# A change to a kernel

A Trainium2 kernel in raw Bass. Each change is traced through the code before it is run; then its result is given, and at the end why.

## The inputs

From the reference program:

~~~python
kernel_name = 'mk_flamingo_gated_d2_seqx_r8_1b5a06'
~~~

The reference program's inputs, by name, type and shape:

~~~text
x: float32 [8, 128, 512]
ctx_4096: float32 [8, 128, 512]
itok_BxS2_0_2047: int32 [8, 128]
g_xattn: float32 [2]
g_ffn: float32 [2]
L0_ffn_gate: float32 [8, 16]
L0_ffn_kernel: float32 [512, 512]
L0_ffn_bias: float32 [512]
L0_ffn_lora_A: float32 [16, 32, 512]
L0_ffn_lora_B: float32 [16, 512, 32]
L0_ffn_lora_A_shared: float32 [32, 512]
L0_ffn_lora_B_shared: float32 [512, 32]
L1_xattn_Wq: float32 [512, 512]
L1_xattn_Wk: float32 [512, 128]
L1_xattn_Wv: float32 [512, 128]
L1_xattn_Wo: float32 [512, 512]
L1_ffn_W_base: float32 [512, 512]
L1_ffn_b_base: float32 [512]
L1_ffn_W_gate: float32 [8, 512]
L1_ffn_W_thr: float32 [1, 512]
L1_ffn_b_thr: float32 [1]
L1_ffn_A: float32 [8, 16, 512]
L1_ffn_B: float32 [8, 512, 16]
~~~

## The kernel

This version passes the check below. Parts that the changes do not touch are left out, as marked.

~~~python
from contextlib import ExitStack
import concourse.bass as bass
import numpy as np
from concourse import mybir
ALU = mybir.AluOpType
ACT = mybir.ActivationFunctionType
AX = mybir.AxisListType
F32 = mybir.dt.float32
F32R = mybir.dt.float32r
I32 = mybir.dt.int32
P = 128
B = 8
D = 512
KC = D // P
SLOTS = 4
GROUPS = B // SLOTS
NL, R0 = 16, 32
H, G, DH = 32, 8, 16
REP = H // G
E, R1 = 8, 16
ER = E * R1
HGW = ER + E + 2
EPS = 1e-5
ROPE_THETA = 10000.0
BANKS = 8
class PsumRing:
    def __init__(self, setup, loop):
        self.place, self.before, self.count = {}, {}, [0] * BANKS
        last = self.assign(setup, False, [None] * BANKS)
        before = list(self.count)
# ... lines 31 to 48 left out
    def bank(self, name):
        return self.place[name][0]
    def nth(self, name, it):
        b, n, in_loop = self.place[name]
        return it * self.per[b] + n if in_loop else n
def setup_uses():
    u = [("GREP",)] + [("AEFF", c) for c in range(KC)] + [("LBT", c) for c in range(KC)]
    u += [("BEFF", h) for h in range(GROUPS)] + [("WBT", c) for c in range(KC)]
    u += [("AST",), ("BST",)] + [("AGT", c) for c in range(KC)] + [("MBT",)]
    return u
def loop_uses():
    u = [("CT", s) for s in range(SLOTS)]
    u += [("XT0", 0), ("XT0", 1), ("KV", 0), ("SIM", 0), ("XT0", 2), ("SIM", 1), ("XT0", 3), ("SIM", 2), ("SIM", 3),
          ("CTX0", 0), ("CTX0", 1), ("KV", 1), ("CTX0", 2), ("CTX0", 3), ("XT1", 0), ("XT1", 1), ("KV", 2),
          ("AX", 0), ("FFN0", 0), ("XT1", 2), ("FFN0", 1), ("XT1", 3), ("KV", 3), ("AX", 1), ("FFN0", 2), ("XT2", 0),
          ("FFN0", 3), ("XT2", 1), ("Q", 0), ("KT", 0), ("Q", 1), ("QN", 0), ("XT2", 2)]
    for s in range(SLOTS + 1):
        if s:
            u.append(("MT", s - 1))
        if s == 1:
            u.append(("XT2", 3))
        if s >= 3:
            u.append(("XT3", s - 3))
        if s >= 2:
            u += [("UT", s - 2, 0), ("UT", s - 2, 1)]
        if s < SLOTS:
            u += [("QT", s, gp) for gp in range(G // 2)]
        if 2 <= s < SLOTS:
            u.append(("CNT", s - 2))
        for g in range(G):
            if s:
                u.append(("S2", s - 1, g))
            if s < SLOTS:
                u.append(("S1", s, g))
            if s == SLOTS and g == 1:
                u.append(("CNT", s - 2))
            if s >= 2 and g == (5 if s == SLOTS else 2):
                u.append(("WO", s - 2))
            if s and g == 5:
                u.append(("PV", s - 1, 0))
        if s + 2 < SLOTS:
            u.append(("Q", s + 2))
        if s == 3:
            u += [("HG", 0), ("BASE", 0)]
        if s + 1 < SLOTS:
            u += [("KT", s + 1), ("QN", s + 1)]
        if s == SLOTS:
            u.append(("HG", 1))
        if s:
            u.append(("PV", s - 1, 1))
    u += [("XT3", 2), ("UT", 3, 0), ("UT", 3, 1), ("BASE", 1), ("HWT", 0), ("HWT", 1), ("CNT", 3), ("HG", 2),
          ("WO", 3), ("BASE", 2), ("XT3", 3), ("FREE", 0), ("FREE", 1), ("HG", 3), ("BASE", 3),
          ("HWT", 2), ("HWT", 3), ("FREE", 2), ("FREE", 3)]
    return u
HT_ORDER = ([("XT1", 0), ("XT1", 1), ("XT1", 2), ("XT1", 3), ("XT2", 0), ("XT2", 1), ("XT2", 2), ("XT2", 3)]
            + [("CNT", 0), ("XT3", 0), ("CNT", 1), ("XT3", 1), ("CNT", 2), ("XT3", 2), ("CNT", 3), ("XT3", 3)])
HT_SIDE = {("XT1", 0): 0, ("XT1", 1): 1, ("XT1", 2): 0, ("XT1", 3): 1, ("XT2", 0): 0, ("XT2", 1): 1, ("XT2", 2): 1,
           ("XT2", 3): 1, ("CNT", 0): 0, ("CNT", 1): 0, ("CNT", 2): 0, ("XT3", 0): 1, ("XT3", 1): 1, ("XT3", 2): 0,
           ("CNT", 3): 1, ("XT3", 3): 0}
XB3_ORDER = (1, 2, 0, 3)
GATE_STEPS = 10
MAX_ROW = 96
def build(nc, x, ctx, pos, g_xattn, g_ffn, gate, w0, bias0, lora_a, lora_b, lora_as, lora_bs,
          wq, wk, wv, wo, w_base, b_base, w_gate, w_thr, b_thr, moe_a, moe_b, out):
    ring = PsumRing(setup_uses(), loop_uses())
    with ExitStack() as stack:
        def sb(name, shape, dt=F32):
            return stack.enter_context(nc.sbuf_tensor(name, [P] + shape, dt))
        def sem(name):
            return stack.enter_context(nc.semaphore(name))
        stack.enter_context(nc.allow_non_contiguous_dma(reason="small tables and LoRA factors"))
        ident = sb("ident", [P])
        mask_r = sb("mask_r", [R0])
        mask_g = sb("mask_g", [2])
# ... lines 123 to 149 left out
        X = sb("X", [SLOTS, D])
        XB = sb("XB", [SLOTS, D])
        C = sb("C", [SLOTS, D])
        V1 = sb("V1", [SLOTS, G, 32])
        KO = sb("KO", [SLOTS, G * DH])
        XN = sb("XN", [2, D])
        HT = sb("HT", [2, KC, 2, P], F32R)
        KT1 = sb("KT1", [2, 2, G * DH])
        KS = sb("KS", [G // 2, 2, 2, 32])
        QN = sb("QN", [2, REP * P], F32R)
        sel_q = sb("sel_q", [G // 2, 6, 32], F32R)
        PR = sb("PR", [SLOTS, P])
        QT = sb("QT", [2, G // 2, REP * P], F32R)
        KBD = sb("KBD", [2, G // 2, 2, P], F32R)
        NM = sb("NM", [REP, G])
        NMHL = sb("NMHL", [REP, 2 * G])
        PT = sb("PT", [G, REP * P])
        CU = sb("CU", [2, REP * P])
        RS = sb("RS", [2, REP, REP])
        AXT = sb("AXT", [2, 2, P], F32R)
        HWT = sb("HWT", [2, 2, P], F32R)
# ... lines 171 to 181 left out
        QO = XB[:, 1]
# ... lines 183 to 193 left out
        psum = [stack.enter_context(nc.psum_tensor(f"bank{n}", [P, 512], F32)) for n in range(BANKS)]
        filled = [sem(f"filled{n}") for n in range(BANKS)]
# ... lines 196 to 214 left out
        ht_hi, ht_lo, acat_hi, acat_lo, braw_ready, bcat_hi, bcat_lo, axt_hi, axt_lo, xb_ready = (
            sem(n) for n in ("ht_hi", "ht_lo", "acat_hi", "acat_lo", "braw_ready", "bcat_hi", "bcat_lo", "axt_hi",
                             "axt_lo", "xb_ready"))
        (k_prod, ko_ready, v_ready, ks_hi, ks_lo, kbd_ready, q_prod, qo_ready, qn_hi, qn_lo, qt_done,
         max1_done, nm_hi, nm_lo, max_rows, max_copied, exp1_done, cu_by_act, cu_by_dve, rs_ready, cn_ready) = (
             sem(n) for n in (
                 "k_prod", "ko_ready", "v_ready", "ks_hi", "ks_lo", "kbd_ready", "q_prod", "qo_ready", "qn_hi",
                 "qn_lo", "qt_done", "max1_done", "nm_hi", "nm_lo", "max_rows", "max_copied", "exp1_done",
                 "cu_by_act", "cu_by_dve", "rs_ready", "cn_ready"))
        hg_ready, base_done, gate_args, gate_exp, gate_step, hw_ready, hwt_hi, hwt_lo, xb3_ready = (
            sem(n) for n in ("hg_ready", "base_done", "gate_args", "gate_exp", "gate_step", "hw_ready", "hwt_hi",
                             "hwt_lo", "xb3_ready"))
        def filled_at(name, it=0):
            return filled[ring.bank(name)], ring.nth(name, it) + 1
        def drained(name, it=0):
            step, s = name[0], (name[1] if len(name) > 1 else 0)
            return {
                "GREP": lambda: (gate_rep_done, 1),
                "LBT": lambda: (lbt_done, s + 1),
                "AEFF": lambda: (aeff_done, s + 1),
                "BEFF": lambda: (beff_done, s + 1),
                "AST": lambda: (ast_lo, 1),
                "BST": lambda: (braw_shared, 2),
                "AGT": lambda: (agt_lo, s + 1),
                "MBT": lambda: (mbt_lo, 1),
                "WBT": lambda: (wb_lo, s + 1),
                "CT": lambda: (ct_ready, slot_n(s, it)),
                "XT0": lambda: (xt0_ready, slot_n(s, it)),
                "SIM": lambda: (exp0_done, slot_n(s, it)),
                "CTX0": lambda: (resid_done, ln_n(0, s, it)),
                "KV": lambda: (v_ready, slot_n(s, it)),
                "XT1": lambda: (ht_lo, ht_n(name, it)),
                "AX": lambda: (axt_lo, pair_n(s, it)),
                "FFN0": lambda: (resid_done, ln_n(1, s, it)),
                "XT2": lambda: (ht_lo, ht_n(name, it)),
                "Q": lambda: (q_prod, 2 * slot_n(s, it)),
                "KT": lambda: (kbd_ready, 2 * slot_n(s, it)),
                "QN": lambda: (qn_lo, slot_n(s, it)),
                "QT": lambda: (qt_done, it * (G // 2) * SLOTS + (G // 2 * s + name[2] + 1)),
                "MT": lambda: (max_rows, slot_n(s, it)),
                "S1": lambda: (max1_done, it * G * SLOTS + (G * s + name[2] + 1)),
                "S2": lambda: (exp1_done, it * G * SLOTS + (G * s + name[2] + 1)),
                "PV": lambda: (cu_by_dve if name[2] else cu_by_act, slot_n(s, it)),
                "UT": lambda: (cn_ready, it * 2 * SLOTS + (2 * s + name[2] + 1)),
                "CNT": lambda: (ht_lo, ht_n(name, it)),
                "WO": lambda: (resid_done, ln_n(2, s, it)),
                "XT3": lambda: (ht_lo, ht_n(name, it)),
                "HG": lambda: (hg_ready, slot_n(s, it)),
                "BASE": lambda: (resid_done, ln_n(3, s, it)),
                "HWT": lambda: (hwt_lo, slot_n(s, it)),
            }[step]()
        def pair_n(p, it):
            return it * (SLOTS // 2) + (p + 1)
        def ln_n(layer, s, it):
            return it * 4 * SLOTS + (layer * SLOTS + s + 1)
        def ht_n(name, it):
            return it * len(HT_ORDER) + (HT_ORDER.index(name) + 1)
        def xb3_n(s, it):
            return it * SLOTS + (XB3_ORDER.index(s) + 1)
        def slot_n(s, it):
            return it * SLOTS + (s + 1)
        block = stack.enter_context(nc.Block())
        @block.sync
        def _(sp):
# ... lines 279 to 305 left out
            sp.wait_ge(wo_lo, 1)
            for s in range(SLOTS):
                sp.dma_start(C[:, s], ctx[s]).then_inc(ctx_in[s], 16)
            def copy_max_rows(it):
                rows = slice(MAX_ROW, MAX_ROW + 2 * G)
                for s in range(SLOTS):
                    sp.wait_ge(max_rows, slot_n(s, it))
                    sp.dma_start(QT[rows, s % 2, 1:G // 2].bitcast(F32), QT[rows, s % 2, 0:1].bitcast(F32).to_broadcast(
                        [2 * G, G // 2 - 1, REP * P])).then_inc(max_copied, 16)
            def store_group(it):
                for s in range(SLOTS):
                    sp.wait_ge(resid_done, ln_n(3, s, it))
                    sp.dma_start(out[it * SLOTS + s], XB[:, s]).then_inc(out_stored[s], 16)
            with sp.Fori(0, GROUPS - 1, 1) as it:
                for s in range(SLOTS):
                    sp.wait_ge(*filled_at(("CTX0", s), it))
                    sp.dma_start(C[:, s], ctx[(it + 1) * SLOTS + s]).then_inc(ctx_in[s], 16)
                copy_max_rows(it)
                for s in XB3_ORDER:
                    sp.wait_ge(xb3_ready, xb3_n(s, it))
                    sp.wait_ge(xn_ready, ln_n(3, s, it))
                    sp.dma_start(X[:, s], x[(it + 1) * SLOTS + s]).then_inc(x_in[s], 16)
                store_group(it)
            copy_max_rows(GROUPS - 1)
            store_group(GROUPS - 1)
            for s in range(SLOTS):
                sp.wait_ge(out_stored[s], 16 * (GROUPS + 1))
        @block.gpsimd
        def _(pool):
# ... lines 335 to 370 left out
            def ln_scale(layer, s, it):
                pool.wait_ge(ln_var, ln_n(layer, s, it))
                pool.tensor_tensor(ve[:, s % 2], mv[:, s % 2, 1:2], eps_t[:], ALU.add).then_inc(ln_eps, 1)
                pool.wait_ge(ln_eps, ln_n(layer, s, it))
                pool.tensor_tensor(rstd[:, s % 2], ve[:, s % 2], half_neg[:], ALU.pow).then_inc(ln_rstd, 1)
# ... lines 376 to 383 left out
            def rotate(dst, a, b, done):
                pool.tensor_tensor(dst[0], a[0], b[1], ALU.add).then_inc(done, 1)
                pool.tensor_tensor(dst[1], a[1], b[0], ALU.add).then_inc(done, 1)
            def k_add(s, it):
                pool.wait_ge(k_prod, 2 * slot_n(s, it))
                a, b = (KT1[:, s % 2, j].rearrange("p (g h d) -> p h g d", g=G, h=2) for j in range(2))
                o = KO[:, s].rearrange("p (g h d) -> p h g d", g=G, h=2)
                rotate([o[:, 0], o[:, 1]], [a[:, 0], a[:, 1]], [b[:, 0], b[:, 1]], ko_ready)
            def k_lo(s, it):
                pool.wait_ge(ks_hi, slot_n(s, it))
                pool.tensor_tensor(KS[:, :, 0, 1], KO[:, s].rearrange("p (g n) -> p g n", n=32), KS[:, :, 0, 0],
                                   ALU.subtract).then_inc(ks_lo, 1)
            def q_add(s, it):
                pool.wait_ge(q_prod, 2 * slot_n(s, it))
                if s:
                    pool.wait_ge(*filled_at(("QN", s - 1), it))
                a, b = (qr[:, j].rearrange("p (g r h d) -> p h g r d", g=G, r=REP, h=2) for j in range(2))
                o = QO.rearrange("p (r g h d) -> p h g r d", g=G, r=REP, h=2)
                rotate([o[:, 0], o[:, 1]], [a[:, 0], a[:, 1]], [b[:, 0], b[:, 1]], qo_ready)
            with pool.Fori(0, GROUPS, 1) as it:
# ... lines 404 to 418 left out
                ln_scale(2, 1, it)
                k_add(3, it)
                ln_scale(2, 2, it)
                ln_scale(2, 3, it)
                k_lo(0, it)
                q_add(0, it)
                for s in range(SLOTS + 1):
                    if s + 1 < SLOTS:
                        q_add(s + 1, it)
                        k_lo(s + 1, it)
                    if s >= 2:
                        ln_scale(3, s - 2, it)
                pool.wait_ge(*filled_at(("QN", SLOTS - 1), it))
                add_bias(1, 1, it)
                add_bias(1, 2, it)
# ... lines 434 to 438 left out
        def _(act):
# ... lines 440 to 450 left out
            def copy(out_ap, in_ap):
                return act.activation(out_ap, in_ap, ACT.Copy)
# ... lines 453 to 479 left out
            def hi_of_transposed(name, it):
                act.wait_ge(*filled_at(name, it))
                copy(HT[:, 0, :, HT_SIDE[name]], psum[ring.bank(name)][:].rearrange("p (c t) -> p c t", c=KC)
                     ).then_inc(ht_hi, 1)
            def exp0(s, it):
                act.wait_ge(max0_ready, slot_n(s, it))
                act.activation(PR[:, s], psum[ring.bank(("SIM", s))][:, 0:P], ACT.Exp, bias=smx[:, s, 0:1],
                               accum_out=smx[:, s, 1:2]).then_inc(exp0_done, 1)
# ... lines 488 to 495 left out
            def b_cat_hi(p, it):
                act.wait_ge(braw_ready, 2 * pair_n(p, it))
                copy(b_cat[:, 0], b_raw[:]).then_inc(bcat_hi, 1)
            def keys_hi(s, it):
                act.wait_ge(ko_ready, 2 * slot_n(s, it))
                if s:
                    act.wait_ge(*filled_at(("KT", s - 1), it))
                copy(KS[:, :, :, 0].bitcast(F32R), KO[:, s].rearrange("p (g n) -> p g n", n=32).unsqueeze(2)
                     .to_broadcast([P, G // 2, 2, 32])).then_inc(ks_hi, 1)
# ... lines 505 to 512 left out
            def key_blocks(s, it):
                act.wait_ge(*filled_at(("KT", s), it))
                for g2 in range(2):
                    act.activation(KBD[:, s % 2, :, g2], psum[ring.bank(("KT", s))][:].rearrange(
                        "p (g t) -> p g t", g=G // 2), ACT.Copy, scale=mask_g[:, g2:g2 + 1]).then_inc(kbd_ready, 1)
            def max_into_queries(s, it):
                act.wait_ge(*filled_at(("MT", s), it))
                copy(QT[MAX_ROW:MAX_ROW + 2 * G, s % 2, 0], psum[ring.bank(("MT", s))][0:2 * G]).then_inc(max_rows, 1)
            def queries_hi(s, it):
                act.wait_ge(*filled_at(("QN", s), it))
                copy(QN[:, 0], psum[ring.bank(("QN", s))][:]).then_inc(qn_hi, 1)
            def experts_to_sbuf(s, it):
                act.wait_ge(*filled_at(("HG", s), it))
                copy(hgs[s // 2][:, s % 2], psum[ring.bank(("HG", s))][:, 0:HGW]).then_inc(hg_ready, 1)
            def gate_exponentials(p, it):
                act.wait_ge(gate_args, 2 * pair_n(p, it))
                act.activation(gt[:, 2 * p:2 * p + 2], gt[:, 2 * p:2 * p + 2], ACT.Exp).then_inc(gate_exp, 1)
            def hi_of_experts(s, it):
                act.wait_ge(*filled_at(("HWT", s), it))
                copy(HWT[:, s % 2, 0], psum[ring.bank(("HWT", s))][:, 0:P]).then_inc(hwt_hi, 1)
            with act.Fori(0, GROUPS, 1) as it:
# ... lines 534 to 560 left out
                hi_of_transposed(("XT2", 0), it)
                hi_of_transposed(("XT2", 1), it)
                key_blocks(0, it)
                queries_hi(0, it)
                hi_of_transposed(("XT2", 2), it)
                for s in range(SLOTS + 1):
                    if s:
                        max_into_queries(s - 1, it)
                    if s == 1:
                        hi_of_transposed(("XT2", 3), it)
                    if s >= 3:
                        hi_of_transposed(("XT3", s - 3), it)
                    if s < SLOTS:
                        for gp in range(G // 2):
                            act.wait_ge(*filled_at(("QT", s, gp), it))
                            copy(QT[:, s % 2, gp], psum[ring.bank(("QT", s, gp))][:]).then_inc(qt_done, 1)
                    if 2 <= s < SLOTS:
                        hi_of_transposed(("CNT", s - 2), it)
                    if s:
                        for g in range(G):
# ... lines 581 to 583 left out
                            if g == 1 and s == SLOTS:
                                hi_of_transposed(("CNT", s - 2), it)
                            if g == 3 and s + 1 < SLOTS:
                                keys_hi(s + 1, it)
                    if s == 0:
                        keys_hi(1, it)
                    if s:
                        act.wait_ge(*filled_at(("PV", s - 1, 0), it))
                        copy(CU[:, 0], psum[ring.bank(("PV", s - 1, 0))][:]).then_inc(cu_by_act, 1)
                    if s == 3:
                        experts_to_sbuf(0, it)
                    if s + 1 < SLOTS:
                        queries_hi(s + 1, it)
                        key_blocks(s + 1, it)
                experts_to_sbuf(1, it)
                hi_of_transposed(("XT3", 2), it)
                gate_exponentials(0, it)
# ... lines 601 to 610 left out
        def _(dve):
            def recip(out_ap, in_ap):
                return dve.reciprocal(out_ap, in_ap)
# ... lines 614 to 618 left out
            def rope(ins):
                step[0] += 1
                ins.then_inc(rope_step, 1)
                dve.wait_ge(rope_step, step[0])
# ... lines 623 to 627 left out
            dve.tensor_reduce(mask_g[MAX_ROW:P], ident[MAX_ROW:P, MAX_ROW:P].rearrange("p (q g) -> p g q", g=2), AX.X,
                              ALU.add).then_inc(masks_made, 1)
            dve.wait_ge(*filled_at(("GREP",)))
            dve.tensor_copy(gate_rep[:].rearrange("p k b -> p (k b)"), psum[ring.bank(("GREP",))][:, 0:KC * B]
                            ).then_inc(gate_rep_done, 1)
            for first, n, scale in ((0, 2, DH ** -0.5), (2, 2, 0.0), (4, 1, DH ** -0.5), (5, 1, 0.0)):
                blocks = ident[:].rearrange("p (g n) -> p g n", n=32).unsqueeze(2).to_broadcast([P, G // 2, n, 32])
                dve.tensor_scalar(sel_q[:, :, first:first + n], blocks, scale, None, ALU.mult).then_inc(masks_made, 1)
            dve.wait_ge(tables_made, 2 + DH // 2)
            dve.wait_ge(pos_in, 16)
            rope(dve.tensor_copy(pos_f[:], pos_i[:]))
# ... lines 639 to 652 left out
            def minus_hi(lo_ap, whole, hi_ap):
                return dve.tensor_tensor(lo_ap, whole, hi_ap.bitcast(F32), ALU.subtract)
# ... lines 655 to 697 left out
            def ln_normalize(layer, s, it):
                dve.wait_ge(ln_rstd, ln_n(layer, s, it))
                if s >= 2:
                    dve.wait_ge(*filled_at((f"XT{layer}", s - 2), it))
                elif layer:
                    dve.wait_ge(*filled_at((f"XT{layer - 1}", s + 2), it))
                dve.tensor_scalar(XN[:, s % 2], X[:, s], mv[:, s % 2, 0:1], rstd[:, s % 2], ALU.subtract,
                                  ALU.mult).then_inc(xn_ready, 1)
            def lo_of_transposed(name, it):
                dve.wait_ge(ht_hi, ht_n(name, it))
                side = HT_SIDE[name]
                minus_hi(HT[:, 1, :, side], psum[ring.bank(name)][:].rearrange("p (c t) -> p c t", c=KC),
                         HT[:, 0, :, side]).then_inc(ht_lo, 1)
# ... lines 711 to 748 left out
            def b_cat_lo(p, it):
                dve.wait_ge(bcat_hi, pair_n(p, it))
                minus_hi(b_cat[:, 1], b_raw[:], b_cat[:, 0]).then_inc(bcat_lo, 1)
# ... lines 752 to 769 left out
            def q_products(s, it):
                dve.wait_ge(*filled_at(("Q", s), it))
                if s:
                    dve.wait_ge(qo_ready, 2 * slot_n(s - 1, it))
                rotate_products(psum[ring.bank(("Q", s))][:], qr[:, 0], qr[:, 1], H, s, it, q_prod)
            def queries_lo(s, it):
                dve.wait_ge(qn_hi, slot_n(s, it))
                minus_hi(QN[:, 1], psum[ring.bank(("QN", s))][:], QN[:, 0]).then_inc(qn_lo, 1)
            def negative_max(s, it):
                dve.wait_ge(max1_done, it * G * SLOTS + G * (s + 1))
                dve.tensor_copy(NMHL[:, :, 0:G].bitcast(F32R), NM[:]).then_inc(nm_hi, 1)
                dve.wait_ge(nm_hi, slot_n(s, it))
                dve.tensor_tensor(NMHL[:, :, G:2 * G], NM[:], NMHL[:, :, 0:G], ALU.subtract).then_inc(nm_lo, 1)
            def attention_rows(s, half, it):
                name = ("UT", s, half)
                n = it * 2 * SLOTS + (2 * s + half + 1)
                dve.wait_ge(*filled_at(name, it))
                u = psum[ring.bank(name)][:].rearrange("p (r j w) -> p r j w", r=REP, j=REP)
                recip(RS[:, half], u[:, :, :, DH]).then_inc(rs_ready, 1)
                dve.wait_ge(rs_ready, n)
                o = cn[:, half * (D // 2):(half + 1) * (D // 2)].rearrange("p (j r d) -> p r j d", j=REP, r=REP)
                dve.tensor_tensor(o, u[:, :, :, 0:DH], RS[:, half].unsqueeze(3).to_broadcast([P, REP, REP, DH]),
                                  ALU.mult).then_inc(cn_ready, 1)
            with dve.Fori(0, GROUPS, 1) as it:
# ... lines 794 to 848 left out
                ln_normalize(2, 2, it)
                q_products(0, it)
                ln_normalize(2, 3, it)
                queries_lo(0, it)
                lo_of_transposed(("XT2", 2), it)
                q_products(1, it)
                for s in range(SLOTS + 1):
                    if s >= 2:
                        attention_rows(s - 2, 0, it)
                        attention_rows(s - 2, 1, it)
                    if s == 1:
                        lo_of_transposed(("XT2", 3), it)
                    if s >= 3:
                        lo_of_transposed(("XT3", s - 3), it)
                    if s >= 2:
# ... lines 864 to 867 left out
                    if s < SLOTS:
                        for g in range(G):
# ... lines 870 to 874 left out
                            dve.tensor_reduce(NM[:, 2 * m:2 * m + 2, 2 * gp:2 * gp + 2],
                                              psum[ring.bank(("S1", s, g))][:].rearrange(
                                                  "p (r g t) -> p r g t", r=2, g=2), AX.X, ALU.max,
                                              negate=True).then_inc(max1_done, 1)
                        negative_max(s, it)
                    if s >= 2:
                        ln_normalize(3, s - 2, it)
                    if s + 1 < SLOTS:
                        queries_lo(s + 1, it)
                    if s:
                        dve.wait_ge(*filled_at(("PV", s - 1, 1), it))
                        dve.tensor_copy(CU[:, 1], psum[ring.bank(("PV", s - 1, 1))][:]).then_inc(cu_by_dve, 1)
                    if s + 2 < SLOTS:
                        q_products(s + 2, it)
                count = [0]
                def gate_op(ins):
                    count[0] += 1
                    ins.then_inc(gate_step, 1)
                    dve.wait_ge(gate_step, it * (SLOTS // 2 * GATE_STEPS) + count[0])
# ... lines 894 to 947 left out
        def _(pe):
# ... lines 949 to 954 left out
            def take(name, it=0, data=lambda it: []):
                before = ring.before[name]
                wait_each(lambda it: ([drained(before, it)] if before is not None else []) + data(it), it)
                return psum[ring.bank(name)]
            def transposes(name, pieces, it=0, data=lambda it: []):
                bank, col = take(name, it, data), 0
                for n, piece in enumerate(pieces):
                    k, m = piece.shape[0], piece.shape[1]
                    last = pe.transpose(bank[0:m, col:col + k], piece, ident[0:k, 0:k])
                    col += k
                last.then_inc(filled[ring.bank(name)], 1)
# ... lines 966 to 1009 left out
            pe.wait_ge(w_kv_in, 32)
            pe.wait_ge(v1_ready, 1)
            pe.wait_ge(max_ones, 1 + G // 2)
            pe.wait_ge(masks_made, 7)
            def contexts(s, it):
                pe.wait_ge(ctx_in[s], 16 * (it + 1))
                transposes(("CT", s), [C[:, s, c * P:(c + 1) * P] for c in range(KC)], it)
            def normalized(layer, s, it):
                pe.wait_ge(xn_ready, ln_n(layer, s, it))
                transposes((f"XT{layer}", s), [XN[:, s % 2, c * P:(c + 1) * P] for c in range(KC)], it)
# ... lines 1020 to 1048 left out
            def queries(s, it):
                side = HT_SIDE[("XT2", s)]
                pe.wait_ge(wq_lo, 1)
                bank = take(("Q", s), it, lambda it: [(ht_lo, ht_n(("XT2", s), it))])
                split_products(bank[:], lambda i, c: HT[:, i, c, side], lambda j, c: wq_s[:, j, c], KC).then_inc(
                    filled[ring.bank(("Q", s))], 1)
            def keys_on_rows(s, it):
                pe.wait_ge(ks_lo, slot_n(s, it))
                transposes(("KT", s), [KS[:, gp].rearrange("p a b n -> p (a b n)") for gp in range(G // 2)], it)
            def queries_to_rows(s, it):
                pe.wait_ge(qo_ready, 2 * slot_n(s, it))
                transposes(("QN", s), [QO[:, r * P:(r + 1) * P] for r in range(REP)], it)
            def queries_on_rows(s, gp, it):
                bank = take(("QT", s, gp), it, lambda it: [(qn_lo, slot_n(s, it))])
                sel = sel_q[:, gp].rearrange("p b n -> p (b n)")
                pe.matmul(bank[:], sel[:, 0:P], QN[:, 0], start=True, stop=False)
                pe.matmul(bank[:], sel[:, 64:64 + P], QN[:, 1], start=False, stop=True).then_inc(
                    filled[ring.bank(("QT", s, gp))], 1)
            def scores_for_max(s, g, it):
                gp, m = g // 2, g % 2
                bank = take(("S1", s, g), it, lambda it: [(kbd_ready, 2 * slot_n(s, it)), drained(("QT", s, gp), it)])
                for r in range(2):
                    col = (2 * m + r) * P
                    mm = pe.matmul(bank[:, r * 2 * P:(r + 1) * 2 * P], QT[:, s % 2, gp, col:col + P],
                                   KBD[:, s % 2, gp].rearrange("p g t -> p (g t)"), start=(r == 0), stop=(r == 1),
                                   skip_group_check=True)
                mm.then_inc(filled[ring.bank(("S1", s, g))], 1)
            def max_on_rows(s, it):
                pe.wait_ge(nm_lo, slot_n(s, it))
                bank = take(("MT", s), it)
                for r in range(REP):
                    mm = pe.transpose(bank[0:2 * G, r * P:(r + 1) * P], NMHL[:, r], ident[:])
                mm.then_inc(filled[ring.bank(("MT", s))], 1)
            def scores_less_max(s, g, it):
                bank = take(("S2", s, g), it, lambda it: [(max_rows, slot_n(s, it)) if g < 2 else
                                                          (max_copied, 16 * slot_n(s, it))])
                pe.matmul(bank[:], KBD[:, s % 2, g // 2, g % 2], QT[:, s % 2, g // 2], start=True, stop=True).then_inc(
                    filled[ring.bank(("S2", s, g))], 1)
            def values(s, half, it):
                bank = take(("PV", s, half), it, lambda it: [
                    (v_ready, slot_n(s, it)), (exp1_done, it * G * SLOTS + (G * s + 4 * (half + 1)))])
                for j in range(4):
                    g = 4 * half + j
                    mm = pe.matmul(bank[32 * j:32 * j + 32], V1[:, s, g], PT[:, g], start=True, stop=True)
                mm.then_inc(filled[ring.bank(("PV", s, half))], 1)
            def values_to_tokens(s, half, it):
                transposes(("UT", s, half), [CU[:, half, r * P:(r + 1) * P] for r in range(REP)], it,
                           lambda it: [(cu_by_dve if half else cu_by_act, slot_n(s, it))])
            def outputs_on_rows(s, it):
                pe.wait_ge(cn_ready, 2 * slot_n(s, it))
                transposes(("CNT", s), [cn[:, c * P:(c + 1) * P] for c in range(KC)], it)
            def attention_out(s, it):
                bank = take(("WO", s), it, lambda it: [(ht_lo, ht_n(("CNT", s), it))])
                side = HT_SIDE[("CNT", s)]
                pe.wait_ge(wo_lo, 1)
                split_products(bank[:], lambda i, c: HT[:, i, c, side], lambda j, c: wo_s[:, j, c], KC).then_inc(
                    filled[ring.bank(("WO", s))], 1)
            def experts_down(s, it):
                side = HT_SIDE[("XT3", s)]
                pe.wait_ge(agt_lo, KC)
                bank = take(("HG", s), it, lambda it: [(ht_lo, ht_n(("XT3", s), it))])
                split_products(bank[:, 0:HGW], lambda i, c: HT[:, i, c, side], lambda j, c: ag_s[:, j, c],
                               KC).then_inc(filled[ring.bank(("HG", s))], 1)
            def base(s, it):
                side = HT_SIDE[("XT3", s)]
                pe.wait_ge(wb_lo, KC)
                split_products(take(("BASE", s), it)[:], lambda i, c: HT[:, i, c, side], lambda j, c: wb_s[:, j, c],
                               KC, last=False)
            def experts_on_rows(s, it):
                pe.wait_ge(hw_ready, slot_n(s, it))
                transposes(("HWT", s), [hgs[s // 2][:, s % 2, 0:ER]], it)
# ... lines 1120 to 1124 left out
            with pe.Fori(0, GROUPS, 1) as it:
# ... lines 1126 to 1154 left out
                normalized(2, 1, it)
                queries(0, it)
                keys_on_rows(0, it)
                queries(1, it)
                queries_to_rows(0, it)
                normalized(2, 2, it)
                for s in range(SLOTS + 1):
                    if s:
                        max_on_rows(s - 1, it)
                    if s == 1:
                        normalized(2, 3, it)
                    if s >= 3:
                        normalized(3, s - 3, it)
                    if s >= 2:
                        values_to_tokens(s - 2, 0, it)
                        values_to_tokens(s - 2, 1, it)
                    if s < SLOTS:
                        for gp in range(G // 2):
                            queries_on_rows(s, gp, it)
                    if 2 <= s < SLOTS:
                        outputs_on_rows(s - 2, it)
                    for g in range(G):
# ... lines 1177 to 1181 left out
                            outputs_on_rows(s - 2, it)
                        if s >= 2 and g == (5 if s == SLOTS else 2):
                            attention_out(s - 2, it)
                        if s and g == 5:
                            values(s - 1, 0, it)
                    if s + 2 < SLOTS:
                        queries(s + 2, it)
                    if s == 3:
                        experts_down(0, it)
                        base(0, it)
                    if s + 1 < SLOTS:
                        keys_on_rows(s + 1, it)
                        queries_to_rows(s + 1, it)
                    if s == SLOTS:
                        experts_down(1, it)
                    if s:
# ... lines 1198 to 1218 left out
_INS = ["x", "ctx_4096", "itok_BxS2_0_2047", "g_xattn", "g_ffn", "L0_ffn_gate", "L0_ffn_kernel", "L0_ffn_bias",
# ... lines 1220 to 1222 left out
def kernel(**inputs):
    import concourse.bacc as bacc
    from concourse.bass_utils import run_bass_kernel_spmd
    nc = bacc.Bacc("TRN2", target_bir_lowering=False, num_devices=1)
    arrays, args = {}, []
    for name in _INS:
        a = np.ascontiguousarray(inputs[name])
        arrays[f"in_{name}"] = a
        args.append(nc.dram_tensor(f"in_{name}", a.shape, mybir.dt.from_np(a.dtype), kind="ExternalInput").ap())
    args.append(nc.dram_tensor("out_0", (B, P, D), F32, kind="ExternalOutput").ap())
    build(nc, *args)
    r = run_bass_kernel_spmd(nc, [arrays], core_ids=[0])
    return r.results[0]["out_0"]
~~~

## The check

Each version is built for the chip and then run in the instruction-level simulator with its race detector on. The run must end, and the outputs must be finite and agree with the reference within bounds. A version can fail by a data race, a semaphore race, a deadlock, NaN or inf, wrong values, a read of memory that it has not written, or a refusal by the build. The simulator fills memory that was never written with NaN and refuses most reads of bytes that still belong to an earlier tile.

## Change 1, to the kernel above

~~~diff
--- before.py
+++ after.py
@@ -61,18 +61,14 @@
     u += [("XT0", 0), ("XT0", 1), ("KV", 0), ("SIM", 0), ("XT0", 2), ("SIM", 1), ("XT0", 3), ("SIM", 2), ("SIM", 3),
           ("CTX0", 0), ("CTX0", 1), ("KV", 1), ("CTX0", 2), ("CTX0", 3), ("XT1", 0), ("XT1", 1), ("KV", 2),
           ("AX", 0), ("FFN0", 0), ("XT1", 2), ("FFN0", 1), ("XT1", 3), ("KV", 3), ("AX", 1), ("FFN0", 2), ("XT2", 0),
-          ("FFN0", 3), ("XT2", 1), ("Q", 0), ("KT", 0), ("Q", 1), ("QN", 0), ("XT2", 2)]
+          ("FFN0", 3), ("XT2", 1), ("Q", 0), ("KT", 0), ("XT2", 2), ("QN", 0), ("Q", 1), ("XT2", 3), ("Q", 2)]
     for s in range(SLOTS + 1):
         if s:
             u.append(("MT", s - 1))
-        if s == 1:
-            u.append(("XT2", 3))
         if s >= 3:
             u.append(("XT3", s - 3))
         if s >= 2:
             u += [("UT", s - 2, 0), ("UT", s - 2, 1)]
-        if s < SLOTS:
-            u += [("QT", s, gp) for gp in range(G // 2)]
         if 2 <= s < SLOTS:
             u.append(("CNT", s - 2))
         for g in range(G):
@@ -84,14 +80,14 @@
                 u.append(("CNT", s - 2))
             if s >= 2 and g == (5 if s == SLOTS else 2):
                 u.append(("WO", s - 2))
+            if g == 4 and s + 1 < SLOTS:
+                u += [("KT", s + 1), ("QN", s + 1)]
             if s and g == 5:
                 u.append(("PV", s - 1, 0))
-        if s + 2 < SLOTS:
-            u.append(("Q", s + 2))
+        if s == 1:
+            u.append(("Q", 3))
         if s == 3:
             u += [("HG", 0), ("BASE", 0)]
-        if s + 1 < SLOTS:
-            u += [("KT", s + 1), ("QN", s + 1)]
         if s == SLOTS:
             u.append(("HG", 1))
         if s:
@@ -102,12 +98,13 @@
     return u
 HT_ORDER = ([("XT1", 0), ("XT1", 1), ("XT1", 2), ("XT1", 3), ("XT2", 0), ("XT2", 1), ("XT2", 2), ("XT2", 3)]
             + [("CNT", 0), ("XT3", 0), ("CNT", 1), ("XT3", 1), ("CNT", 2), ("XT3", 2), ("CNT", 3), ("XT3", 3)])
-HT_SIDE = {("XT1", 0): 0, ("XT1", 1): 1, ("XT1", 2): 0, ("XT1", 3): 1, ("XT2", 0): 0, ("XT2", 1): 1, ("XT2", 2): 1,
+HT_SIDE = {("XT1", 0): 0, ("XT1", 1): 1, ("XT1", 2): 0, ("XT1", 3): 1, ("XT2", 0): 0, ("XT2", 1): 1, ("XT2", 2): 0,
            ("XT2", 3): 1, ("CNT", 0): 0, ("CNT", 1): 0, ("CNT", 2): 0, ("XT3", 0): 1, ("XT3", 1): 1, ("XT3", 2): 0,
            ("CNT", 3): 1, ("XT3", 3): 0}
 XB3_ORDER = (1, 2, 0, 3)
 GATE_STEPS = 10
 MAX_ROW = 96
+QBUF = 3
 def build(nc, x, ctx, pos, g_xattn, g_ffn, gate, w0, bias0, lora_a, lora_b, lora_as, lora_bs,
           wq, wk, wv, wo, w_base, b_base, w_gate, w_thr, b_thr, moe_a, moe_b, out):
     ring = PsumRing(setup_uses(), loop_uses())
@@ -157,9 +154,8 @@
         KT1 = sb("KT1", [2, 2, G * DH])
         KS = sb("KS", [G // 2, 2, 2, 32])
         QN = sb("QN", [2, REP * P], F32R)
-        sel_q = sb("sel_q", [G // 2, 6, 32], F32R)
         PR = sb("PR", [SLOTS, P])
-        QT = sb("QT", [2, G // 2, REP * P], F32R)
+        QT = sb("QT", [QBUF, G // 2, REP * P], F32R)
         KBD = sb("KBD", [2, G // 2, 2, P], F32R)
         NM = sb("NM", [REP, G])
         NMHL = sb("NMHL", [REP, 2 * G])
@@ -215,11 +211,11 @@
         ht_hi, ht_lo, acat_hi, acat_lo, braw_ready, bcat_hi, bcat_lo, axt_hi, axt_lo, xb_ready = (
             sem(n) for n in ("ht_hi", "ht_lo", "acat_hi", "acat_lo", "braw_ready", "bcat_hi", "bcat_lo", "axt_hi",
                              "axt_lo", "xb_ready"))
-        (k_prod, ko_ready, v_ready, ks_hi, ks_lo, kbd_ready, q_prod, qo_ready, qn_hi, qn_lo, qt_done,
+        (k_prod, ko_ready, v_ready, ks_hi, ks_lo, kbd_ready, q_prod, qo_ready, qn_hi, qn_lo, q_spread,
          max1_done, nm_hi, nm_lo, max_rows, max_copied, exp1_done, cu_by_act, cu_by_dve, rs_ready, cn_ready) = (
              sem(n) for n in (
                  "k_prod", "ko_ready", "v_ready", "ks_hi", "ks_lo", "kbd_ready", "q_prod", "qo_ready", "qn_hi",
-                 "qn_lo", "qt_done", "max1_done", "nm_hi", "nm_lo", "max_rows", "max_copied", "exp1_done",
+                 "qn_lo", "q_spread", "max1_done", "nm_hi", "nm_lo", "max_rows", "max_copied", "exp1_done",
                  "cu_by_act", "cu_by_dve", "rs_ready", "cn_ready"))
         hg_ready, base_done, gate_args, gate_exp, gate_step, hw_ready, hwt_hi, hwt_lo, xb3_ready = (
             sem(n) for n in ("hg_ready", "base_done", "gate_args", "gate_exp", "gate_step", "hw_ready", "hwt_hi",
@@ -250,7 +246,6 @@
                 "Q": lambda: (q_prod, 2 * slot_n(s, it)),
                 "KT": lambda: (kbd_ready, 2 * slot_n(s, it)),
                 "QN": lambda: (qn_lo, slot_n(s, it)),
-                "QT": lambda: (qt_done, it * (G // 2) * SLOTS + (G // 2 * s + name[2] + 1)),
                 "MT": lambda: (max_rows, slot_n(s, it)),
                 "S1": lambda: (max1_done, it * G * SLOTS + (G * s + name[2] + 1)),
                 "S2": lambda: (exp1_done, it * G * SLOTS + (G * s + name[2] + 1)),
@@ -306,12 +301,26 @@
             sp.wait_ge(wo_lo, 1)
             for s in range(SLOTS):
                 sp.dma_start(C[:, s], ctx[s]).then_inc(ctx_in[s], 16)
-            def copy_max_rows(it):
+            def spread_queries(s, it):
+                sp.wait_ge(qn_hi, slot_n(s, it))
+                if s == QBUF:
+                    sp.wait_ge(*filled_at(("S2", s - QBUF, G - 1), it))
+                sp.wait_ge(qn_lo, slot_n(s, it))
+                for part in range(3):
+                    sp.dma_start(QT[32 * part:32 * part + 32, s % QBUF].bitcast(F32),
+                                 QN[:, part // 2].bitcast(F32).rearrange("(g n) c -> n g c", n=32)).then_inc(
+                                     q_spread, 16)
+            def copy_max_rows(s, it):
                 rows = slice(MAX_ROW, MAX_ROW + 2 * G)
+                sp.wait_ge(max_rows, slot_n(s, it))
+                sp.dma_start(QT[rows, s % QBUF, 1:G // 2].bitcast(F32), QT[rows, s % QBUF, 0:1].bitcast(F32).to_broadcast(
+                    [2 * G, G // 2 - 1, REP * P])).then_inc(max_copied, 16)
+            def queries_and_max(it):
+                spread_queries(0, it)
                 for s in range(SLOTS):
-                    sp.wait_ge(max_rows, slot_n(s, it))
-                    sp.dma_start(QT[rows, s % 2, 1:G // 2].bitcast(F32), QT[rows, s % 2, 0:1].bitcast(F32).to_broadcast(
-                        [2 * G, G // 2 - 1, REP * P])).then_inc(max_copied, 16)
+                    if s + 1 < SLOTS:
+                        spread_queries(s + 1, it)
+                    copy_max_rows(s, it)
             def store_group(it):
                 for s in range(SLOTS):
                     sp.wait_ge(resid_done, ln_n(3, s, it))
@@ -320,13 +329,13 @@
                 for s in range(SLOTS):
                     sp.wait_ge(*filled_at(("CTX0", s), it))
                     sp.dma_start(C[:, s], ctx[(it + 1) * SLOTS + s]).then_inc(ctx_in[s], 16)
-                copy_max_rows(it)
+                queries_and_max(it)
                 for s in XB3_ORDER:
                     sp.wait_ge(xb3_ready, xb3_n(s, it))
                     sp.wait_ge(xn_ready, ln_n(3, s, it))
                     sp.dma_start(X[:, s], x[(it + 1) * SLOTS + s]).then_inc(x_in[s], 16)
                 store_group(it)
-            copy_max_rows(GROUPS - 1)
+            queries_and_max(GROUPS - 1)
             store_group(GROUPS - 1)
             for s in range(SLOTS):
                 sp.wait_ge(out_stored[s], 16 * (GROUPS + 1))
@@ -419,13 +428,15 @@
                 ln_scale(2, 1, it)
                 k_add(3, it)
                 ln_scale(2, 2, it)
-                ln_scale(2, 3, it)
                 k_lo(0, it)
                 q_add(0, it)
+                ln_scale(2, 3, it)
+                k_lo(1, it)
                 for s in range(SLOTS + 1):
                     if s + 1 < SLOTS:
                         q_add(s + 1, it)
-                        k_lo(s + 1, it)
+                    if s + 2 < SLOTS:
+                        k_lo(s + 2, it)
                     if s >= 2:
                         ln_scale(3, s - 2, it)
                 pool.wait_ge(*filled_at(("QN", SLOTS - 1), it))
@@ -517,7 +528,7 @@
                         "p (g t) -> p g t", g=G // 2), ACT.Copy, scale=mask_g[:, g2:g2 + 1]).then_inc(kbd_ready, 1)
             def max_into_queries(s, it):
                 act.wait_ge(*filled_at(("MT", s), it))
-                copy(QT[MAX_ROW:MAX_ROW + 2 * G, s % 2, 0], psum[ring.bank(("MT", s))][0:2 * G]).then_inc(max_rows, 1)
+                copy(QT[MAX_ROW:MAX_ROW + 2 * G, s % QBUF, 0], psum[ring.bank(("MT", s))][0:2 * G]).then_inc(max_rows, 1)
             def queries_hi(s, it):
                 act.wait_ge(*filled_at(("QN", s), it))
                 copy(QN[:, 0], psum[ring.bank(("QN", s))][:]).then_inc(qn_hi, 1)
@@ -561,19 +572,15 @@
                 hi_of_transposed(("XT2", 0), it)
                 hi_of_transposed(("XT2", 1), it)
                 key_blocks(0, it)
+                hi_of_transposed(("XT2", 2), it)
                 queries_hi(0, it)
-                hi_of_transposed(("XT2", 2), it)
+                hi_of_transposed(("XT2", 3), it)
+                keys_hi(1, it)
                 for s in range(SLOTS + 1):
                     if s:
                         max_into_queries(s - 1, it)
-                    if s == 1:
-                        hi_of_transposed(("XT2", 3), it)
                     if s >= 3:
                         hi_of_transposed(("XT3", s - 3), it)
-                    if s < SLOTS:
-                        for gp in range(G // 2):
-                            act.wait_ge(*filled_at(("QT", s, gp), it))
-                            copy(QT[:, s % 2, gp], psum[ring.bank(("QT", s, gp))][:]).then_inc(qt_done, 1)
                     if 2 <= s < SLOTS:
                         hi_of_transposed(("CNT", s - 2), it)
                     if s:
@@ -584,17 +591,18 @@
                             if g == 1 and s == SLOTS:
                                 hi_of_transposed(("CNT", s - 2), it)
                             if g == 3 and s + 1 < SLOTS:
-                                keys_hi(s + 1, it)
-                    if s == 0:
-                        keys_hi(1, it)
+                                queries_hi(s + 1, it)
+                                key_blocks(s + 1, it)
+                    elif s + 1 < SLOTS:
+                        queries_hi(s + 1, it)
+                        key_blocks(s + 1, it)
+                    if s + 2 < SLOTS:
+                        keys_hi(s + 2, it)
                     if s:
                         act.wait_ge(*filled_at(("PV", s - 1, 0), it))
                         copy(CU[:, 0], psum[ring.bank(("PV", s - 1, 0))][:]).then_inc(cu_by_act, 1)
                     if s == 3:
                         experts_to_sbuf(0, it)
-                    if s + 1 < SLOTS:
-                        queries_hi(s + 1, it)
-                        key_blocks(s + 1, it)
                 experts_to_sbuf(1, it)
                 hi_of_transposed(("XT3", 2), it)
                 gate_exponentials(0, it)
@@ -630,9 +638,8 @@
             dve.wait_ge(*filled_at(("GREP",)))
             dve.tensor_copy(gate_rep[:].rearrange("p k b -> p (k b)"), psum[ring.bank(("GREP",))][:, 0:KC * B]
                             ).then_inc(gate_rep_done, 1)
-            for first, n, scale in ((0, 2, DH ** -0.5), (2, 2, 0.0), (4, 1, DH ** -0.5), (5, 1, 0.0)):
-                blocks = ident[:].rearrange("p (g n) -> p g n", n=32).unsqueeze(2).to_broadcast([P, G // 2, n, 32])
-                dve.tensor_scalar(sel_q[:, :, first:first + n], blocks, scale, None, ALU.mult).then_inc(masks_made, 1)
+            dve.wait_ge(masks_made, 2)
+            dve.tensor_scalar(mask_g[0:MAX_ROW], mask_g[0:MAX_ROW], DH ** -0.5, None, ALU.mult).then_inc(masks_made, 1)
             dve.wait_ge(tables_made, 2 + DH // 2)
             dve.wait_ge(pos_in, 16)
             rope(dve.tensor_copy(pos_f[:], pos_i[:]))
@@ -849,15 +856,15 @@
                 ln_normalize(2, 2, it)
                 q_products(0, it)
                 ln_normalize(2, 3, it)
+                lo_of_transposed(("XT2", 2), it)
                 queries_lo(0, it)
-                lo_of_transposed(("XT2", 2), it)
                 q_products(1, it)
+                lo_of_transposed(("XT2", 3), it)
+                q_products(2, it)
                 for s in range(SLOTS + 1):
                     if s >= 2:
                         attention_rows(s - 2, 0, it)
                         attention_rows(s - 2, 1, it)
-                    if s == 1:
-                        lo_of_transposed(("XT2", 3), it)
                     if s >= 3:
                         lo_of_transposed(("XT3", s - 3), it)
                     if s >= 2:
@@ -876,16 +883,16 @@
                                               psum[ring.bank(("S1", s, g))][:].rearrange(
                                                   "p (r g t) -> p r g t", r=2, g=2), AX.X, ALU.max,
                                               negate=True).then_inc(max1_done, 1)
+                            if g == 4 and s + 1 < SLOTS:
+                                queries_lo(s + 1, it)
                         negative_max(s, it)
                     if s >= 2:
                         ln_normalize(3, s - 2, it)
-                    if s + 1 < SLOTS:
-                        queries_lo(s + 1, it)
                     if s:
                         dve.wait_ge(*filled_at(("PV", s - 1, 1), it))
                         dve.tensor_copy(CU[:, 1], psum[ring.bank(("PV", s - 1, 1))][:]).then_inc(cu_by_dve, 1)
-                    if s + 2 < SLOTS:
-                        q_products(s + 2, it)
+                    if s == 1:
+                        q_products(3, it)
                 count = [0]
                 def gate_op(ins):
                     count[0] += 1
@@ -1010,7 +1017,7 @@
             pe.wait_ge(w_kv_in, 32)
             pe.wait_ge(v1_ready, 1)
             pe.wait_ge(max_ones, 1 + G // 2)
-            pe.wait_ge(masks_made, 7)
+            pe.wait_ge(masks_made, 4)
             def contexts(s, it):
                 pe.wait_ge(ctx_in[s], 16 * (it + 1))
                 transposes(("CT", s), [C[:, s, c * P:(c + 1) * P] for c in range(KC)], it)
@@ -1058,19 +1065,13 @@
             def queries_to_rows(s, it):
                 pe.wait_ge(qo_ready, 2 * slot_n(s, it))
                 transposes(("QN", s), [QO[:, r * P:(r + 1) * P] for r in range(REP)], it)
-            def queries_on_rows(s, gp, it):
-                bank = take(("QT", s, gp), it, lambda it: [(qn_lo, slot_n(s, it))])
-                sel = sel_q[:, gp].rearrange("p b n -> p (b n)")
-                pe.matmul(bank[:], sel[:, 0:P], QN[:, 0], start=True, stop=False)
-                pe.matmul(bank[:], sel[:, 64:64 + P], QN[:, 1], start=False, stop=True).then_inc(
-                    filled[ring.bank(("QT", s, gp))], 1)
             def scores_for_max(s, g, it):
                 gp, m = g // 2, g % 2
-                bank = take(("S1", s, g), it, lambda it: [(kbd_ready, 2 * slot_n(s, it)), drained(("QT", s, gp), it)])
+                bank = take(("S1", s, g), it, lambda it: [(kbd_ready, 2 * slot_n(s, it)), (q_spread, 48 * slot_n(s, it))])
                 for r in range(2):
                     col = (2 * m + r) * P
-                    mm = pe.matmul(bank[:, r * 2 * P:(r + 1) * 2 * P], QT[:, s % 2, gp, col:col + P],
-                                   KBD[:, s % 2, gp].rearrange("p g t -> p (g t)"), start=(r == 0), stop=(r == 1),
+                    mm = pe.matmul(bank[:, r * 2 * P:(r + 1) * 2 * P], QT[0:MAX_ROW, s % QBUF, gp, col:col + P],
+                                   KBD[0:MAX_ROW, s % 2, gp].rearrange("p g t -> p (g t)"), start=(r == 0), stop=(r == 1),
                                    skip_group_check=True)
                 mm.then_inc(filled[ring.bank(("S1", s, g))], 1)
             def max_on_rows(s, it):
@@ -1082,7 +1083,7 @@
             def scores_less_max(s, g, it):
                 bank = take(("S2", s, g), it, lambda it: [(max_rows, slot_n(s, it)) if g < 2 else
                                                           (max_copied, 16 * slot_n(s, it))])
-                pe.matmul(bank[:], KBD[:, s % 2, g // 2, g % 2], QT[:, s % 2, g // 2], start=True, stop=True).then_inc(
+                pe.matmul(bank[:], KBD[:, s % 2, g // 2, g % 2], QT[:, s % QBUF, g // 2], start=True, stop=True).then_inc(
                     filled[ring.bank(("S2", s, g))], 1)
             def values(s, half, it):
                 bank = take(("PV", s, half), it, lambda it: [
@@ -1155,22 +1156,19 @@
                 normalized(2, 1, it)
                 queries(0, it)
                 keys_on_rows(0, it)
+                normalized(2, 2, it)
+                queries_to_rows(0, it)
                 queries(1, it)
-                queries_to_rows(0, it)
-                normalized(2, 2, it)
+                normalized(2, 3, it)
+                queries(2, it)
                 for s in range(SLOTS + 1):
                     if s:
                         max_on_rows(s - 1, it)
-                    if s == 1:
-                        normalized(2, 3, it)
                     if s >= 3:
                         normalized(3, s - 3, it)
                     if s >= 2:
                         values_to_tokens(s - 2, 0, it)
                         values_to_tokens(s - 2, 1, it)
-                    if s < SLOTS:
-                        for gp in range(G // 2):
-                            queries_on_rows(s, gp, it)
                     if 2 <= s < SLOTS:
                         outputs_on_rows(s - 2, it)
                     for g in range(G):
@@ -1182,16 +1180,16 @@
                             outputs_on_rows(s - 2, it)
                         if s >= 2 and g == (5 if s == SLOTS else 2):
                             attention_out(s - 2, it)
+                        if g == 4 and s + 1 < SLOTS:
+                            keys_on_rows(s + 1, it)
+                            queries_to_rows(s + 1, it)
                         if s and g == 5:
                             values(s - 1, 0, it)
-                    if s + 2 < SLOTS:
-                        queries(s + 2, it)
+                    if s == 1:
+                        queries(3, it)
                     if s == 3:
                         experts_down(0, it)
                         base(0, it)
-                    if s + 1 < SLOTS:
-                        keys_on_rows(s + 1, it)
-                        queries_to_rows(s + 1, it)
                     if s == SLOTS:
                         experts_down(1, it)
                     if s:
@@ -1223,7 +1221,7 @@
 def kernel(**inputs):
     import concourse.bacc as bacc
     from concourse.bass_utils import run_bass_kernel_spmd
-    nc = bacc.Bacc("TRN2", target_bir_lowering=False, num_devices=1)
+    nc = bacc.Bacc("TRN2", target_bir_lowering=False, num_devices=1, dynamic_dma_scratch_size=8192)
     arrays, args = {}, []
     for name in _INS:
         a = np.ascontiguousarray(inputs[name])
~~~

### Trace

1. Hunks in order.
- `loop_uses`: QT uses go. XT2/Q move earlier, and `("KT", s + 1), ("QN", s + 1)` move inside the g loop at g == 4.
- `HT_SIDE[("XT2", 2)]` becomes 0. `QBUF = 3` is new.
- Buffers: `sel_q` is removed and `QT` grows from 2 to 3 slots. `KBD` stays at 2.
- Semaphores: `qt_done` becomes `q_spread`, and the drain entry for QT goes.
- sync: `spread_queries` issues three DMAs QN to QT. `copy_max_rows` is taken per slot.
- gpsimd: `k_lo` runs one slot earlier.
- scalar: the QT copies go. `queries_hi(s + 1)` and `key_blocks(s + 1)` move to g == 3, and `keys_hi(s + 2)` moves earlier.
- vector: the `sel_q` writes become a scaling of `mask_g[0:MAX_ROW]`. `queries_lo` and `q_products` move.
- tensor: `masks_made` 7 becomes 4, S1 uses rows 0:96, S2 uses `s % QBUF`, and the calls move.
- DMA scratch is set to 8192.

2. Bank order against PE order. Uses give KT0, XT2.2, QN0, Q1, XT2.3, Q2. PE calls `keys_on_rows(0)`, `normalized(2, 2)`, `queries_to_rows(0)`, `queries(1)`, `normalized(2, 3)`, `queries(2)`, which is equal. In the loop both place KT and QN at g == 4 before PV at g == 5, and Q3 at the end of s == 1. The bodies of `assign` and `wait_each` are left out, so bank numbers cannot be formed.

3. `masks_made`. The old total of 7 held 4 from `sel_q` and 1 from the printed reduce, so 2 are hidden. The new total is 2 + 1 + 1 = 4. `wait_ge(masks_made, 2)` covers the two earlier vector writes, and the printed reduce writes only rows 96 and up. The scale 0.25 moves from queries to key rows 0 to 95, an exact power of two. The max rows keep scale 1, so S1, NM and S2 agree in scale.

4. Does `q_spread` mix slots? Each slot adds 3 × 16 = 48. S1(0, g) of trip 0 waits for 48. Spread(1) needs QN(1), which PE fills after S1(0, 4) has seen 48. Spread(2) likewise follows 96, and trip 1's slot 0 waits for 240 with 192 already seen. The full count is always reached before the next slot's DMAs are issued, which also protects QN from `queries_hi(s + 1)`.

5. Are QT slots reused safely? Spread(3) writes slot 0 after `filled_at(("S2", 0, 7))`. Spread(0) of trip 1 follows QN(0) of that trip, later in PE order than S2(3, 7), and matmuls complete in program order. Rows 0 to 95 are safe.

6. Sync order is spread0, spread1, copy0, spread2, copy1, spread3, copy2, copy3. Copy0 needs max_rows(0), which ACT gives at the start of s = 1. QN(2) comes at s = 1, g == 4, after S2(0, 2) has used copy0. No cycle shows in these lines.

7. Who writes every QT row that is read? Before, `copy(QT[:, s % 2, gp], psum[...][:])` wrote all 128 partitions, with `sel_q` zeros giving rows 96 to 127. Now parts 0, 1, 2 write rows 0 to 31, 32 to 63 and 64 to 95. `max_into_queries` writes `QT[MAX_ROW:MAX_ROW + 2 * G, s % QBUF, 0]`, rows 96 to 111, and `copy_max_rows` repeats those 16 rows for gp 1 to 3. Rows 112 to 127 have no printed writer.

8. Are those rows read? S1 stops at 96. S2 is `pe.matmul(bank[:], KBD[:, s % 2, g // 2, g % 2], QT[:, s % QBUF, g // 2], ...)`, all 128 rows. Its first call S2(0, 0), trip 0, s = 1, contracts over rows 112 to 127 of slot 0. Even if KBD is zero there, 0 times the NaN fill is NaN. Lines 335 to 370 of the set-up are left out. The diff adds no QT fill, and the old full-height copy gave QT its zeros. On the printed lines this is a read of unwritten memory.

9. The DMA source is `QN[:, part // 2].bitcast(F32).rearrange("(g n) c -> n g c", n=32)`. Dim 0 is n with 32 partitions, and g steps 32 whole partitions in a later dim. The Trainium skill, in "DMA: Bandwidth & Descriptors", says such an SBUF-side pattern builds and runs but takes the partition from dim 0 only and applies later steps inside that partition's row. A QN row is 2 × 512 × 4 = 4096 bytes, so g = 1 would start 131072 bytes further on and g = 3 393216 bytes further on, past the 224 KiB of a partition. Whether the simulator models this is not shown. If it does, the read leaves the tensor.

10. Does moving `key_blocks` leave KBD safe? At s = 1, ACT reaches `key_blocks(2)` at g == 3. It waits only for KT(2), which PE issues after S2(0, 4) and S1(1, 4), and it writes `KBD[:, 0]` for all gp. PE then issues S2(0, 5), S2(0, 6) and S2(0, 7), which read `KBD[:, 0, 2]` and `KBD[:, 0, 3]`. They wait for `max_copied` and their banks, and nothing makes ACT wait for them. The old position was after all of slot 0's exponentials. This is a data race, repeated at s = 2 on slot 1.

11. Growth: QT adds 8192 bytes per partition, `sel_q` frees 3072, and the scratch is set to 8192. By the Trainium skill's "SBUF" page the reserve was 16 KiB, so growth is covered.

12. Weighing. Step 8 is met at S2(0, 0), before the KBD race of step 10, which first touches S2(0, 5). Step 9, if modelled, is met earlier still and is also an access out of bounds. Both earlier faults point to reading bytes never written or outside the tensor. The forecast is G, with the KBD race (B) and a NaN report (E) as the nearest alternatives.

Verdict before the run: it reads memory that it has not written, or goes out of bounds (chance of passing: 4 in 100).

### Result

The version was refused by the build.

~~~text
AssertionError: Cannot rearrange SBTensorHandle or PSumTensorHandle across different partitions
  line 272, in build: @block.sync
  line 332, in _: queries_and_max(it)
  line 319, in queries_and_max: spread_queries(0, it)
  line 311, in spread_queries: QN[:, part // 2].bitcast(F32).rearrange("(g n) c -> n g c", n=32)).then_inc(
~~~

## Trying a fix

Step 9 names the source pattern. The refusal, through `queries_and_max` and `spread_queries(0, it)`, is for `rearrange("(g n) c -> n g c", n=32)`: g would step across partitions. A repair needs four separate 32-partition sources and a matching count. Steps 8 and 10 leave two later faults, mended too.

~~~diff
--- before.py
+++ after.py
@@ -308,7 +308,7 @@
                 sp.wait_ge(qn_lo, slot_n(s, it))
                 for part in range(3):
-                    sp.dma_start(QT[32 * part:32 * part + 32, s % QBUF].bitcast(F32),
-                                 QN[:, part // 2].bitcast(F32).rearrange("(g n) c -> n g c", n=32)).then_inc(
-                                     q_spread, 16)
+                    for gp in range(G // 2):
+                        sp.dma_start(QT[32 * part:32 * part + 32, s % QBUF, gp].bitcast(F32),
+                                     QN[32 * gp:32 * gp + 32, part // 2].bitcast(F32)).then_inc(q_spread, 16)
             def copy_max_rows(s, it):
                 rows = slice(MAX_ROW, MAX_ROW + 2 * G)
@@ -593,7 +593,7 @@
                             if g == 3 and s + 1 < SLOTS:
                                 queries_hi(s + 1, it)
-                                key_blocks(s + 1, it)
                     elif s + 1 < SLOTS:
                         queries_hi(s + 1, it)
+                    if s + 1 < SLOTS:
                         key_blocks(s + 1, it)
                     if s + 2 < SLOTS:
@@ -1068,5 +1068,6 @@
             def scores_for_max(s, g, it):
                 gp, m = g // 2, g % 2
-                bank = take(("S1", s, g), it, lambda it: [(kbd_ready, 2 * slot_n(s, it)), (q_spread, 48 * slot_n(s, it))])
+                bank = take(("S1", s, g), it, lambda it: [(kbd_ready, 2 * slot_n(s, it)),
+                                                          (q_spread, 48 * (G // 2) * slot_n(s, it))])
                 for r in range(2):
                     col = (2 * m + r) * P
@@ -1084,5 +1085,6 @@
                 bank = take(("S2", s, g), it, lambda it: [(max_rows, slot_n(s, it)) if g < 2 else
                                                           (max_copied, 16 * slot_n(s, it))])
-                pe.matmul(bank[:], KBD[:, s % 2, g // 2, g % 2], QT[:, s % QBUF, g // 2], start=True, stop=True).then_inc(
+                rows = slice(0, MAX_ROW + 2 * G)
+                pe.matmul(bank[:], KBD[rows, s % 2, g // 2, g % 2], QT[rows, s % QBUF, g // 2], start=True, stop=True).then_inc(
                     filled[ring.bank(("S2", s, g))], 1)
             def values(s, half, it):
~~~

Each DMA now stays within 32 source and 32 destination partitions. Twelve per slot add 192, which `S1` awaits. `S2` reads only the 112 written rows, and `key_blocks` follows the last exponential that consumes its old `KBD` slot. The new risk is the bank reuse after `KT`: if the left-out allocator rotates through eight banks, `S1(s, 7)` follows `KT`, which leaves no cycle. Space is unchanged, but the left-out memory budget remains a smaller risk. Chance of passing: 72 in 100.

The patched version passed the check.

The run confirms that the patched version builds and passes; it was not run on a chip. Slicing the four sources cures the refusal. The 112-row `S2` and the later `key_blocks` were not tested alone, so neither is proven needed. Moving `key_blocks` gives up its early place at g == 3, and the forecast about bank reuse after `KT` guessed at the left-out allocator. Twelve DMAs per slot replace three.

## Why change 1 failed

The rule comes from the library's check, as the message states it: an SBUF tensor may not be rearranged across partitions. `sb` puts P = 128 partitions in front of every tensor, so the leading axis that the string splits is the partition axis. Before the change, `sel_q` matmuls moved the query rows through PSUM, and no printed DMA reshaped that axis. The skill page on DMA gives a reason for such a rule, since the partition is taken from dim 0 only.

On a chip. The build refuses this version, so no program exists and nothing reaches a chip.

The trace in hindsight. Step 9 stood at the right line and named the partition step in a later dim, but took the page's "builds and runs" as settling that the builder accepts it. Step 12 then weighed a race, NaN and unwritten memory without a refusal by the build. A string that splits the partition axis of an SBUF tensor made a refusal the first candidate, ahead of every runtime fault.

Step 8 stands as a reading of the printed lines: `S2` contracted over rows 112 to 127 of `QT`, which have no printed writer. The left-out set-up could fill them, and no run tested it. The patched version lacks it, since `scores_less_max` cuts both operands to 112 rows. Step 10's hazard also stands on the printed lines, untested: no printed wait holds `key_blocks(2)` back until S2(0, 5) to S2(0, 7) have read `KBD[:, 0]`. Whether each of those reads races or is ordered after the overwrite, and so takes the new keys, depends on the left-out bank allocator. The patched version lacks it too: `key_blocks` now follows the scalar engine's g loop, while KT keeps its place at g == 4.

To carry over. When a change reshapes an SBUF or PSUM tensor with `rearrange`, for a DMA or for any other instruction, check whether the string regroups the leading partition axis, and count a refusal by the build among the outcomes before tracing what the bytes would be.
